# Macaron transformer block: routed experts, causal attention, then routed experts again

A Trainium2 kernel in raw Bass, and a series of changes to it. Each change is traced through the code, then its result is given.

The kernel runs a routed expert layer, causal attention and the same expert layer again over eight sequences of 256 tokens. All engines walk one list of stages from `stage_order`, which weaves normalisation, routing, dispatch, expert matmuls, combination and attention together; PE accumulates in `psS`, `psY` and the two banks of `psM`. Weights and activations are split into high and low float16 parts, with Pool computing the low parts of `w1` and `wsm` from a staging ring `w1s` and from `wsml`. Pool also makes the constants, zeroes the 64 padding columns of `yT` and prefills `vst` with zeros and columns of ones. Ordering across engines comes from counting semaphores such as `zeros_made`, `w1_split`, `wsm_split`, `oh_ready` and `y_taken`, each wait at a threshold fixed when the kernel is built.

## The inputs

The reference program's inputs, by name, type and shape:

~~~text
L0_attn_hidden_states: float32 [8, 256, 128]
L0_attn_Wq: float32 [128, 256]
L0_attn_Wk: float32 [128, 256]
L0_attn_Wv: float32 [128, 128]
L0_attn_Wo: float32 [128, 128]
L0_ffn_Wr: float32 [128, 8]
L0_ffn_W1: float32 [8, 128, 512]
L0_ffn_b1: float32 [8, 512]
L0_ffn_W2: float32 [8, 512, 128]
L0_ffn_b2: float32 [8, 128]
~~~

## The kernel

This version passes the check below. Parts that the changes do not touch are left out, as marked.

~~~python
import concourse.bass as bass
from concourse import mybir
from contextlib import ExitStack
P = 128
B, T, C = 8, 256, 128
E, HID, K_TOP = 8, 512, 2
CAP = int(T / E * 1.25)
HEADS, F, HD = 16, 16, C // 16
TT = T // P
NT = B * TT
GB = 4
NG = B // GB
GT = GB * TT
SLOTS = E * CAP
KT = 3
SP_ = KT * P
GS = GB * CAP
HC = HID // P
NP = B // 2
PT = 2 * T
PTT = 2 * TT
LN_RING = 4
VW = 32
W1_RING = 7
WARM_UP = 64
LN_EPS = 1e-5
DEN_EPS = 1e-5
BIG = 1e30
HEAD_ORDER = [0, 2, 4, 6, 1, 3, 5, 7, 8, 10, 12, 14, 9, 11, 13, 15]
HALF = HEADS // 2
ROWS = 4 * F
LOADS = 6
A_RING = 6
ON_SCALAR = {("dph", 0, 0), ("dph", 0, 1), ("dph", 1, 0), ("dph", 1, 1), ("dpl", 0, 0), ("dpl", 1, 0),
             ("ot", 1, 0), ("v", 1), ("v", 2), ("v", 3), ("v", 6), ("v", 7),
             ("xe", 0), ("xe", 1), ("xe", 3), ("xe", 4), ("xe", 5)}
SPLIT_BEHIND = {("nm", 0, 1): 1, ("c2", 0, 0): 2, ("ps", 0, 0): 1, ("up", 0, 0, 0): 1, ("up", 0, 0, 1): 1,
                ("up", 0, 0, 2): 1, ("up", 0, 0, 3): 1}
MISC = ("wc", "rx", "rl", "bt", "xt", "lg", "ps", "ot", "pw", "dph", "dpl", "yt", "cb", "qk", "v", "ox", "oT", "wo")
def weave(main, *sides):
    behind = [[] for _ in main]
    for start, every, stages in sides:
        for j, stage in enumerate(stages):
            behind[min(int(start + j * every), len(main) - 1)].append(stage)
    out = []
    for entry, extra in zip(main, behind):
        out += entry + extra
    return out
def stage_order():
    def norm(which, pair):
        return [("ln1", which, pair), ("lnx", which, pair), ("ln2", which, pair)]
    def choose(l, g):
        return [("lg", l, g, 1), ("c1", l, g), ("c2", l, g), ("ps", l, g)]
    def spread(l, g):
        return [("sm", l, g), ("pw", l, g)] + [("ot", l, g, i) for i in range(GB)]
    def dispatch(l, g):
        return [(kind, l, g, i) for i in range(GB) for kind in ("dph", "dpl")]
    def combine(l, g):
        cb = [("cb", l, g, i) for i in range(GB)]
        if (l, g) == (1, NG - 1):
            return [("yt", l, g, 1), ("yt", l, g, 2), ("yl", l, g, 1), ("yt", l, g, 3), ("ca", l, g),
                    ("yl", l, g, 2), ("yl", l, g, 3)] + cb
        return [("yt", l, g, 1), ("yt", l, g, 2), ("yl", l, g, 1), ("yl", l, g, 2)] + cb
    def weigh(l, g):
        return [("yt", l, g, 0), ("yl", l, g, 0)]
    def heads(p):
        return [("qk", p, w, c) for w in range(2) for c in range(2)]
    def experts(l, g):
        main = [[("up", l, g, 0)]]
        for e in range(E):
            if e + 1 < E:
                main.append([("up", l, g, e + 1)])
            main.append([("down", l, g, e)])
        return main
    order = [("wc",), ("rx", 0), ("ln1", 0, 0), ("rx", 1), ("ln1", 0, 1), ("warm", 6, 0), ("rl", 0), ("nm", 0, 0),
             ("rl", 1), ("nm", 0, 1), ("warm", 30, 1), ("bt",)]
    c, d = choose(0, 0), dispatch(0, 0)
    order += c[1:3] + [("warm", 10, 2), c[3], ("warm", 8, 3)] + weave([[x] for x in d], (4, 1, norm(0, 2)))
    order += weave(experts(0, 0), (.5, .5, norm(0, 3)), (0, 1, [("xt", 0, 2), ("lg", 0, 1, 0)]), (3.5, 1, [("xt", 0, 3)]),
                   (4.5, 1, choose(0, 1)), (4.5, 2, [("ex", 0, 0), ("ex", 0, 1), ("sq", 0)]),
                   (11, 1, spread(0, 0)[:1]), (8, 1, dispatch(0, 1)), (12, 1, spread(0, 0)[1:4]),
                   (22, 0, [("yt", 0, 0, 0), ("ot", 0, 0, 2), ("yl", 0, 0, 0), ("ot", 0, 0, 3)]))
    order += weave(experts(0, 1), (0, .5, combine(0, 0)), (2.5, 1, norm(1, 0)), (7.5, .5, [("xt", 1, 0)]), (8, .5, heads(0)),
                   (6.5, 2, spread(0, 1)[:1]), (12, 0, [("ld", 0)]), (10.5, .5, spread(0, 1)[1:]), (14, 1, weigh(0, 1)),
                   (10.5, 1, norm(1, 1)), (14.5, 1.5, [("v", 0), ("v", 1), ("xt", 1, 1)]))
    main = []
    for n in range(B * HEADS // 2):
        main.append([("sc",) + divmod(n, HEADS // 2)])
        if n >= 3 and n % 2:
            b, q = divmod((n - 3) // 2, HEADS // 4)
            main[-1] += [("av", b, q)] + ([("xe", b, q // 2)] if q % 2 else [])
    sides = [(1, 1.5, [("ld", 1)]), (0, 1, combine(0, 1)), (1, 1, heads(1)), (5.5, 2, [("v", 2), ("v", 3)]),
             (5, 1, norm(1, 2)), (10.5, 2, [("xt", 1, 2)]), (11.5, 2, heads(2)), (9, 1.5, norm(1, 3)),
             (21, .7, [("xt", 1, 3)]), (23, 2, heads(3))]
    for b in range(B):
        if b >= 2:
            sides.append((8 * (b - 1) - 2.5, 1, [("ld", b)]))
        if b >= 4:
            sides.append((8 * (b - 3) + 2.5, 0, [("v", b)]))
        if b < B - 1:
            sides.append((8 * (b + 1) + 3, 2, [("ox", b), ("oT", b), ("wo", b)]))
    sides += [(26.5, 1.5, norm(2, 0)), (36, 1, [("xt", 2, 0), ("lg", 1, 0, 0)]), (41, 1.5, norm(2, 1)),
              (46, .5, [("xt", 2, 1)]), (48.5, 1, choose(1, 0)), (54, .7, dispatch(1, 0)),
              (58.5, 2, norm(2, 2) + [("ex", 1, 0), ("sq", 1)])]
    order += weave(main, *sides)
# ... lines 106 to 115 left out
def macaron_program(nc, x_in, wq_in, wk_in, wv_in, wo_in, wr_in, w1_in, b1_in, w2_in, b2_in, out):
    f32, f16, i32 = mybir.dt.float32, mybir.dt.float16, mybir.dt.int32
    ALU, ACT, AX = mybir.AluOpType, mybir.ActivationFunctionType, mybir.AxisListType
    ORDER = stage_order()
# ... lines 120 to 127 left out
    def before(stage, kind):
        return count_of[stage].get(kind, 0)
    ctx = ExitStack()
    with ctx:
        def sb(name, shape, dt=f32):
            return ctx.enter_context(nc.sbuf_tensor(name, shape, dt))
        def sem(name):
            return ctx.enter_context(nc.semaphore(name))
# ... lines 136 to 167 left out
        bias_rows = hid[0:E * HC + E, 1, 0, 0:P]
        yT = sb("yT", [P, 2, GB, SP_])
        yp = sb("yp", [P, 2, GB * P])
        y16 = sb("y16", [P, 2, GB, SP_], f16)
# ... lines 172 to 180 left out
        w1s = amat[:, 1:6, :, :].rearrange("p s h c -> p (s h c)")[:, 0:W1_RING * HID].rearrange("p (s c) -> p s c", c=HID)
        vst = sb("vst", [P, 4, TT, HEADS // 2, 2 * VW])
        xy = sb("xy", [P, 2, 2, T])
        den = sb("den", [P, 16, 2])
# ... lines 185 to 197 left out
        psS = ctx.enter_context(nc.psum_tensor("psS", [P, 4, 512], f32))
        psY = ctx.enter_context(nc.psum_tensor("psY", [P, 2, 512], f32))
        psM = ctx.enter_context(nc.psum_tensor("psM", [P, 2, 512], f32))
        scr = nc.dram_tensor("qk_parts", [NP, 2, 2, 2, 2, P, T], f16, kind="Internal").ap()
# ... lines 202 to 207 left out
        eps_made, ones_made, consts_made = sem("eps_made"), sem("ones_made"), sem("consts_made")
        zeros_made = sem("zeros_made")
        wsm_hi, wsm_split = sem("wsm_hi"), sem("wsm_split")
        w1_hi, w1_split = sem("w1_hi"), sem("w1_split")
        bank_ready = [sem(f"bank_ready{c}") for c in range(2)]
# ... lines 213 to 217 left out
        diff_ready, exp_ready = sem("diff_ready"), sem("exp_ready")
        sel_ready, prob_split, oh_ready = sem("sel_ready"), sem("prob_split"), sem("oh_ready")
        h_ready, h_taken = sem("h_ready"), sem("h_taken")
        y_ready, y_taken = sem("y_ready"), sem("y_taken")
# ... lines 222 to 230 left out
        def wait_ready(eng, stage):
            k = item[stage]
            eng.wait_ge(bank_ready[k % 2], k // 2 + 1)
        def wait_taken(eng, stage):
            k = item[stage]
            eng.wait_ge(bank_taken[k % 2], k // 2 + 1)
        def by_scalar(stage):
            return (stage[:2] if stage[0] in ("v", "xe") else stage[:3]) in ON_SCALAR
        def move(eng, dst, src):
            if eng is nc.scalar:
                return eng.activation(dst, src, ACT.Copy)
            return eng.tensor_copy(dst, src)
        def move_out(eng, s):
# ... lines 244 to 251 left out
            elif kind in ("dph", "dpl"):
                _, l, g, i = s
                wait_ready(eng, s)
                move(eng, xe[:, parity(l, g), int(kind == "dpl"), :, i * CAP:(i + 1) * CAP],
                     bank(s)[:, 0:SLOTS].rearrange("p (e c) -> p e c", e=E)).then_inc(taken(s), 1)
            elif kind == "v":
                b = s[1]
                if b < 4:
                    eng.wait_ge(zeros_made, 2)
                if b >= 4:
                    eng.wait_ge(av_done, 4 * (b - 3))
                wait_ready(eng, s)
                v = bank(s)[:, 0:T].rearrange("p (t h a d) -> p t h a d", t=TT, h=HEADS // 2, a=2)
                for a in range(2):
                    c0 = a * (VW + HD)
                    ins = move(eng, vst[:, b % 4, :, :, c0:c0 + HD], v[:, :, :, a, :])
                ins.then_inc(taken(s), 1)
            elif kind == "xe":
# ... lines 270 to 274 left out
        def last_unit(stage):
            return stage[0] == "cb" and stage[1:3] == units[-1]
        def weighted(stage):
            _, l, g, k = stage
            if (l, g) == units[-1] and k >= KT - 1:
                half = k - (KT - 1)
                return KT - 1, slice(half * GB // 2, (half + 1) * GB // 2)
            return k, slice(0, GB)
        def weighted_in(stage):
            k, rows = weighted(stage)
            w = (rows.stop - rows.start) * P
            return (yp[:, nth[stage] % 2, 0:w].rearrange("p (b c) -> p b c", c=C),
                    y16[:, 0, rows, k * P:(k + 1) * P], y16[:, 1, rows, k * P:(k + 1) * P])
        def bank(stage):
            return psS[:, stage[3], :] if last_unit(stage) else psM[:, item[stage] % 2, :]
        def bank16(stage):
            return bank(stage).bitcast(f16)
        def taken(stage):
            return bank_taken[item[stage] % 2]
        def token_parts(which, p):
            if which == 1:
                return xa[:, :, :, :], xTa[:, :, :, :]
            q = slice(PTT * (p % 2), PTT * (p % 2 + 1))
            return xf[:, p // 2, :, q, :], xTf[:, :, q, :]
        def parity(l, g):
            return (l * NG + g) % 2
        WR, WQ, WV = slice(0, 8), (8, 264), 520
        def by_half(row, w, j):
            return row[:, WQ[w] + j * P:WQ[w] + (j + 1) * P].rearrange("p (f a c) -> p f a c", f=F, c=2)
        def from_heads(w, j):
            return wsml[:, WQ[w]:WQ[w] + 256].rearrange("p (a j c f) -> p j f a c", j=2, c=2, f=F)[:, j]
        def in_half(pair):
            return 4 * (pair // 4) + 2 * (pair % 2) + (pair % 4) // 2
# ... lines 308 to 310 left out
            def load_x(c):
                sp.dma_start(x[:, 4 * c:4 * c + 4, :],
                             x_in[2 * c:2 * c + 2].rearrange("b (t p) c -> p (b t) c", p=P)).then_inc(x_loaded[c], 16)
            load_x(0)
            load_x(1)
            sp.dma_start(bias_rows[0:E * HC], b1_in.rearrange("e (h c) -> (e h) c", c=P)).then_inc(bias_loaded, 16)
            sp.dma_start(bias_rows[E * HC:], b2_in).then_inc(bias_loaded, 16)
            for e in range(E):
                if e >= W1_RING:
                    sp.wait_ge(w1_split, e - W1_RING + 1)
                sp.dma_start(w1s[:, e % W1_RING, :], w1_in[e]).then_inc(w1_loaded[e], 16)
                sp.dma_start(w2[:, e, :, :], w2_in[e].rearrange("(h p) c -> p h c", p=P)).then_inc(w2_loaded[e], 16)
                if e in (1, 2):
                    load_x(e + 1)
                elif e == 4:
                    sp.dma_start(wsml[:, 8:264], wq_in).then_inc(wqkv_loaded, 16)
                    sp.dma_start(wsml[:, 264:520], wk_in).then_inc(wqkv_loaded, 16)
                    sp.dma_start(wsml[:, 520:648], wv_in).then_inc(wqkv_loaded, 16)
                    sp.dma_start(wo[:, :], wo_in).then_inc(wo_loaded, 16)
            n_stored = 0
            for s in ORDER:
                if s[0] == "qk":
                    _, p, w, c = s
                    wait_taken(sp, s)
                    sp.dma_start(scr[p, w, c].rearrange("b a r t -> r (b a) t"),
                                 qk16[:, w, c, :, :, :]).then_inc(qk_stored[2 * w + c], 16)
                elif s[0] == "ld":
                    b = s[1]
                    p = b // 2
                    for c in range(4):
                        sp.wait_ge(qk_stored[c], 16 * (p + 1))
                    if b >= 2:
                        sp.wait_ge(s_ready, (b - 1) * HEADS // 2)
                    for j in range(2):
                        row = ROWS * j
                        q, k = scr[p, 0, j, b % 2], scr[p, 1, j, b % 2]
                        q = q.rearrange("a (f h) t -> (a f) (h t)", f=F).unsqueeze(1).broadcast_to([2 * F, 2, HALF * T])
                        k = k.rearrange("a (f h) t -> f a (h t)", f=F)
                        sp.dma_start(stack[row:row + ROWS, b % 2, 0, :, :], q).then_inc(stack_loaded[b % 2], 16)
                        for part in range(2):
                            r = row + 2 * F * part
                            sp.dma_start(stack[r:r + 2 * F, b % 2, 1, :, :], k).then_inc(stack_loaded[b % 2], 16)
                elif s[0] == "cb" and s[1] == 1:
                    _, _, g, i = s
                    wait_taken(sp, s)
                    b = g * GB + i
                    sp.dma_start(out[b].rearrange("(t p) c -> p t c", p=P),
                                 x[:, TT * b:TT * b + TT, :]).then_inc(stored, 16)
                    n_stored += 1
            sp.wait_ge(stored, 16 * n_stored)
        @block.gpsimd
        def _(pool):
            steps = [0]
            def link(ins):
                steps[0] += 1
                ins.then_inc(pool_step, 1)
                pool.wait_ge(pool_step, steps[0])
            pool.memset(eps[:, :], LN_EPS).then_inc(eps_made, 1)
            pool.memset(ident16[:, :], 0.0)
            pool.memset(ones16[:, :], 1.0).then_inc(ones_made, 1)
            pool.iota(iota_i, pattern=[[1, CAP]], base=1, channel_multiplier=0)
            pool.iota(rank_i, pattern=[[-1, E]], base=E, channel_multiplier=0)
            link(pool.memset(ident[:, :], 0.0))
            pool.memset(mean[:, :], 1.0 / P).then_inc(mean_made, 1)
            pool.affine_select(out=ident16[:, :], in_=ident16[:, :], pattern=[[-1, P]], compare_op=ALU.not_equal,
                               fill=1.0, base=0, channel_multiplier=1)
            pool.affine_select(out=ident[:, :], in_=ident[:, :], pattern=[[-1, P]], compare_op=ALU.not_equal,
                               fill=1.0, base=0, channel_multiplier=1)
            pool.affine_select(out=upper16[:, :], in_=ones16[:, :], pattern=[[1, P]], compare_op=ALU.is_gt,
                               fill=0.0, base=0, channel_multiplier=-1)
            pool.tensor_copy(iota[:, :], iota_i)
            pool.tensor_copy(rank[:, :], rank_i).then_inc(consts_made, 1)
            pool.memset(oh[:, :, :, SLOTS:], 0.0)
            pm = pmask[:, :].rearrange("p (b k a e) -> p b k a e", b=GB, k=KT, a=2)
            link(pool.memset(pmask[:, :], 1.0))
            link(pool.affine_select(out=pm, in_=pm, pattern=[[0, GB], [P, KT], [0, 2], [-CAP, E]],
                                    compare_op=ALU.is_ge, fill=0.0, base=0, channel_multiplier=1))
            last = pool.affine_select(out=pm, in_=pm, pattern=[[0, GB], [-P, KT], [0, 2], [CAP, E]],
                                      compare_op=ALU.is_gt, fill=0.0, base=CAP, channel_multiplier=-1)
            last.then_inc(consts_made, 1)
            pool.memset(yT[:, :, :, SLOTS:], 0.0).then_inc(zeros_made, 1)
            for p in range(2):
                pool.wait_ge(first_hi, p + 1)
                parts = token_parts(0, p)[0]
                pool.tensor_tensor(parts[:, 1], xn[:, p], parts[:, 0], ALU.subtract).then_inc(first_split, 1)
            pool.wait_ge(wsm_hi, 1)
            pool.tensor_tensor(wsm[:, 1, WR], wsml[:, WR], wsm[:, 0, WR], ALU.subtract).then_inc(wsm_split, 1)
            for e in range(E):
                pool.wait_ge(w1_hi, e + 1)
                pool.tensor_tensor(w1[:, 1, e, :], w1s[:, e % W1_RING, :], w1[:, 0, e, :], ALU.subtract).then_inc(w1_split, 1)
            pool.wait_ge(wsm_hi, 2)
            for w in range(2):
                for j in range(2):
                    pool.tensor_tensor(by_half(wsm[:, 1, :], w, j), from_heads(w, j), by_half(wsm[:, 0, :], w, j), ALU.subtract)
            pool.tensor_tensor(wsm[:, 1, WV:], wsml[:, WV:], wsm[:, 0, WV:], ALU.subtract).then_inc(wsm_split, 1)
            pool.wait_ge(wsm_split, 2)
            link(pool.memset(vst[:, :, :, :, :], 0.0))
            pool.memset(vst[:, :, :, :, 2 * HD:2 * HD + 1], 1.0)
            pool.memset(vst[:, :, :, :, VW + 2 * HD + 1:VW + 2 * HD + 2], 1.0).then_inc(zeros_made, 1)
            for s in ORDER:
                if s[0] == "sc":
                    n = nth[s]
                    pool.wait_ge(s_taken, n + 1)
                    d = amat[:, n % A_RING, :, 0:2 * P].rearrange("p h (c t) -> p h c t", t=P)
                    pool.affine_select(out=d, in_=d, pattern=[[0, 2], [0, 2], [1, P]], compare_op=ALU.is_ge,
                                       fill=0.0, base=0, channel_multiplier=-1).then_inc(a_ready, 1)
        @block.scalar
        def _(act):
            act.dma_start(wsml[:, WR], wr_in).then_inc(wr_loaded, 16)
            act.wait_ge(eps_made, 1)
            act.activation(warm[:, :], eps[:, :], ACT.Sqrt)
            def split_w1(e):
                act.wait_ge(w1_loaded[e], 16)
                act.activation(w1[:, 0, e, :], w1s[:, e % W1_RING, :], ACT.Copy).then_inc(w1_hi, 1)
            n_w1 = 0
            for s in ORDER:
                kind = s[0]
                n = nth[s]
                if kind == "ln1":
                    act.wait_ge(var_ready, n + 1)
                    act.activation(std[:, n % LN_RING, :], meanvar[:, n % LN_RING, :, 1], ACT.Sqrt,
                                   bias=eps[:, :]).then_inc(std_ready, 1)
                elif kind == "rx":
                    p = s[1]
                    wait_ready(act, s)
                    act.activation(xr[:, p, :], bank(s), ACT.Copy).then_inc(taken(s), 1)
                elif kind == "nm":
                    p = s[2]
                    act.wait_ge(nm_ready, p + 1)
                    for i in range(PTT):
                        ins = act.activation(xn[:, p, i, :], x[:, PTT * p + i, :], ACT.Identity,
                                             bias=nmr[:, p, i:i + 1], scale=rstd[:, p, i:i + 1])
                    ins.then_inc(act_step, 1)
                    act.wait_ge(act_step, p + 1)
                    act.activation(token_parts(0, p)[0][:, 0], xn[:, p], ACT.Copy).then_inc(first_hi, 1)
                elif kind == "bt":
                    wait_ready(act, s)
                    act.activation(biasT[:, :], bank(s)[:, 0:E * HC + E], ACT.Copy).then_inc(taken(s), 1)
                elif kind == "ex":
                    act.wait_ge(sel_ready, n + 1)
                    if n == 0:
                        act.wait_ge(diff_scaled, 1)
                    ld = ldiff[:, parity(*s[1:])]
                    act.activation(ld, ld, ACT.Exp).then_inc(exp_ready, 1)
                elif kind == "sq":
                    act.activation(warm[:, :], eps[:, :], ACT.Sqrt)
                elif by_scalar(s):
                    move_out(act, s)
                elif kind == "up":
                    _, l, g, e = s
                    if n >= 2:
                        act.wait_ge(y_ready, n - 1)
                    if n == 0:
                        wait_taken(act, ("bt",))
                    for c in range(HC):
                        if c % 2 == 0:
                            act.wait_ge(h_ready, 2 * n + c // 2 + 1)
                        ins = act.activation(hid[:, n % 2, c, :], psS[:, 2 * (n % 2) + c // 2, (c % 2) * GS:(c % 2 + 1) * GS],
                                             ACT.Relu, bias=biasT[:, e * HC + c:e * HC + c + 1])
                    ins.then_inc(h_taken, 1)
                elif kind == "down":
                    _, l, g, e = s
                    if n == 0:
                        act.wait_ge(zeros_made, 1)
                    act.wait_ge(y_ready, n + 1)
                    act.activation(yT[:, parity(l, g), :, e * CAP:(e + 1) * CAP],
                                   psY[:, n % 2, 0:GS].rearrange("p (b c) -> p b c", b=GB), ACT.Identity,
                                   bias=biasT[:, E * HC + e:E * HC + e + 1]).then_inc(y_taken, 1)
                elif kind == "yt":
                    _, l, g, k = s
                    wait_taken(act, s)
                    if k == 0 and n:
                        wait_ready(act, ("cb",) + units[units.index((l, g)) - 1] + (GB - 1,))
                    full, hi, _ = weighted_in(s)
                    act.activation(hi, full, ACT.Copy).then_inc(yh_ready, 1)
                elif kind == "qk":
                    _, p, w, c = s
                    wait_ready(act, s)
                    if p:
# ... lines 490 to 515 left out
        def _(dve):
            steps = [0]
            def link(ins):
                steps[0] += 1
                ins.then_inc(dve_step, 1)
                dve.wait_ge(dve_step, steps[0])
            def over_experts(t):
                return t[:, :].unsqueeze(2).broadcast_to([P, GT, E])
            ranks = rank[:, :].unsqueeze(1).broadcast_to([P, GT, E])
            dve.wait_ge(consts_made, 1)
            for s in ORDER:
# ... lines 527 to 532 left out
                elif kind == "rl":
# ... lines 534 to 538 left out
                    if p:
                        wait_taken(dve, s)
                        link(dve.tensor_reduce(lmax[:, :], lg[:, :, :], AX.X, ALU.max))
                        dve.tensor_tensor(ldiff[:, 0], lg[:, :, :], over_experts(lmax), ALU.subtract).then_inc(diff_ready, 1)
                elif kind == "nm":
                    p = s[2]
                    dve.wait_ge(std_ready, p + 1)
                    link(dve.reciprocal(rstd[:, p, :], std[:, p, :]))
                    dve.scalar_tensor_tensor(out=nmr[:, p, :], in0=meanvar[:, p, :, 0], scalar=-1.0, in1=rstd[:, p, :],
                                             op0=ALU.mult, op1=ALU.mult).then_inc(nm_ready, 1)
                elif kind == "ln1":
# ... lines 550 to 555 left out
                    for i in range(PTT):
                        ins = dve.bn_stats(stats[:, n % LN_RING, i, :], x[:, PTT * p + i, :])
                    link(ins)
                    for i in range(PTT):
                        ins = dve.bn_aggr(meanvar[:, n % LN_RING, i, :], stats[:, n % LN_RING, i, :])
                    ins.then_inc(var_ready, 1)
                elif kind == "lnx":
                    _, which, p = s
                    r = nth[("ln1",) + s[1:]] % LN_RING
                    dve.wait_ge(std_ready, nth[("ln1",) + s[1:]] + 1)
                    link(dve.reciprocal(rstd[:, r, :], std[:, r, :]))
                    if n < 2:
                        dve.wait_ge(first_split, n + 1)
                    for i in range(PTT):
                        ins = dve.tensor_scalar(xn[:, n % 2, i, :], x[:, PTT * p + i, :], meanvar[:, r, i, 0:1],
                                                rstd[:, r, i:i + 1], ALU.subtract, ALU.mult)
                    link(ins)
                elif kind == "ln2":
                    _, which, p = s
# ... lines 575 to 577 left out
                    elif which == 2:
                        wait_ready(dve, ("dpl", 0, p // 2, GB - 1))
                    link(dve.tensor_copy(parts[:, 0], xn[:, n % 2]))
                    dve.tensor_tensor(parts[:, 1], xn[:, n % 2], parts[:, 0], ALU.subtract).then_inc(x_split, 1)
                elif kind == "xt":
# ... lines 583 to 586 left out
                elif kind == "lg":
# ... lines 588 to 592 left out
                    if half:
                        wait_taken(dve, s)
                        link(dve.tensor_reduce(lmax[:, :], lg[:, :, :], AX.X, ALU.max))
                        dve.tensor_tensor(ldiff[:, parity(l, g)], lg[:, :, :], over_experts(lmax), ALU.subtract).then_inc(diff_ready, 1)
                elif kind == "c1":
                    ld = ldiff[:, parity(*s[1:])]
                    dve.wait_ge(diff_ready, n + 1)
                    link(dve.scalar_tensor_tensor(out=cand[:, :, :], in0=ld, scalar=0.0, in1=ranks,
                                                  op0=ALU.is_ge, op1=ALU.mult))
                    link(dve.tensor_reduce(cmax[:, :], cand[:, :, :], AX.X, ALU.max))
                    link(dve.tensor_tensor(sel1[:, :, :], cand[:, :, :], over_experts(cmax), ALU.is_equal))
                    link(dve.scalar_tensor_tensor(out=rest[:, :, :], in0=sel1[:, :, :], scalar=-BIG, in1=ld,
                                                  op0=ALU.mult, op1=ALU.add))
                elif kind == "c2":
                    link(dve.tensor_reduce(lmax[:, :], rest[:, :, :], AX.X, ALU.max))
                    link(dve.tensor_tensor(cand[:, :, :], rest[:, :, :], over_experts(lmax), ALU.is_ge))
                    link(dve.tensor_tensor(cand[:, :, :], cand[:, :, :], ranks, ALU.mult))
                    link(dve.tensor_reduce(cmax[:, :], cand[:, :, :], AX.X, ALU.max))
                    link(dve.tensor_tensor(rest[:, :, :], cand[:, :, :], over_experts(cmax), ALU.is_equal))
                    dve.tensor_tensor(sel[:, :, :, :].rearrange("p a b e -> p b a e"),
                                      sel1[:, :, :].rearrange("p (b a) e -> p b a e", a=TT),
# ... lines 614 to 618 left out
                elif kind == "sm":
                    dve.wait_ge(exp_ready, n + 1)
                    lexp = ldiff[:, parity(*s[1:])]
                    link(dve.tensor_reduce(esum[:, :], lexp, AX.X, ALU.add))
                    link(dve.reciprocal(cmax[:, :], esum[:, :]))
                    link(dve.scalar_tensor_tensor(out=prob[:, :, :], in0=lexp, scalar=0.5,
                                                  in1=over_experts(cmax), op0=ALU.mult, op1=ALU.mult))
                    link(dve.tensor_copy(p16[:, :, 0, :], prob[:, :, :]))
                    dve.tensor_tensor(p16[:, :, 1, :], prob[:, :, :], p16[:, :, 0, :], ALU.subtract).then_inc(prob_split, 1)
                elif kind == "ps":
# ... lines 629 to 636 left out
                    for i in range(GB):
                        dve.tensor_tensor(
                            oh[:, parity(*s[1:]), TT * i:TT * i + TT, 0:SLOTS].rearrange("p a (e c) -> p a e c", e=E),
                            iota[:, :].unsqueeze(1).unsqueeze(1).broadcast_to([P, TT, E, CAP]),
                            key[:, :, i, :].unsqueeze(3).broadcast_to([P, TT, E, CAP]),
                            ALU.is_equal).then_inc(oh_ready, 1)
                elif kind == "pw":
                    _, l, g = s
# ... lines 645 to 651 left out
                    wait_taken(dve, s)
                    link(dve.tensor_reduce(pslot[:, parity(l, g), :], pm.rearrange("p (s a) -> p s a", a=2 * E), AX.X, ALU.add))
                elif kind in ("ot", "dph", "dpl", "v", "xe"):
                    if not by_scalar(s):
# ... lines 656 to 681 left out
                elif kind == "ox":
                    wait_ready(dve, s)
                    r = bank(s).rearrange("p (g c) -> p g c", c=VW)
                    link(dve.tensor_scalar(den[:, :, :], r[:, :, 2 * HD:2 * HD + 2], DEN_EPS, None, ALU.add))
                    link(dve.reciprocal(rden[:, :, :], den[:, :, :]))
                    dve.tensor_tensor(onorm[:, :, :].rearrange("p t (g a d) -> p (t g) a d", a=2, d=HD),
                                      r[:, :, 0:2 * HD].rearrange("p g (a d) -> p g a d", a=2),
                                      rden[:, :, :].unsqueeze(3).broadcast_to([P, 16, 2, HD]), ALU.mult).then_inc(taken(s), 1)
                elif kind == "wo":
                    b = s[1]
# ... lines 692 to 695 left out
        def _(pe):
            mm = pe.matmul
            def take_bank(stage):
                k = item[stage]
                if k >= 2:
                    pe.wait_ge(bank_taken[k % 2], k // 2)
            def three(dst, lhs, rhs):
                mm(dst, lhs(0), rhs(0), start=True, stop=False)
                mm(dst, lhs(0), rhs(1), start=False, stop=False)
                return mm(dst, lhs(1), rhs(0), start=False, stop=True)
            def combine_tiles(dst, l, g, i, tiles, opened=False):
                for t in range(TT):
                    for k in tiles:
                        for a in range(2):
                            ins = mm(dst[:, t * P:(t + 1) * P], ohT[:, parity(l, g), i, k, t * P:(t + 1) * P],
                                     y16[:, a, i, k * P:(k + 1) * P], start=(not opened and k + a == 0),
                                     stop=(k == KT - 1 and a == 1 and (t == TT - 1 or not opened)))
                return ins
            pe.wait_ge(ones_made, 1)
            def keep_warm(count):
                for _ in range(count):
                    mm(psS[:, 0, 0:P], ones16[:, :], ones16[:, :], start=True, stop=True)
            keep_warm(WARM_UP)
            pe.wait_ge(consts_made, 1)
            for s in ORDER:
# ... lines 721 to 756 left out
                elif kind == "lg":
                    _, l, g, half = s
                    wait_taken(pe, ("xt", 2 * l, 2 * g + half))
                    if n == 0:
                        pe.wait_ge(wsm_split, 1)
                    for t in range(PTT):
                        for a in range(2):
# ... lines 764 to 788 left out
                elif kind in ("dph", "dpl"):
# ... lines 790 to 792 left out
                    if kind == "dph":
                        pe.wait_ge(oh_ready, nth[("ps",) + s[1:3]] * GB + i + 1)
                    for t in range(TT):
                        last = mm(m[:, 0:SLOTS], xf[:, parity(*s[1:3]), int(kind == "dpl"), TT * i + t, :],
                                  oh[:, parity(*s[1:3]), TT * i + t, 0:SLOTS],
                                  start=(t == 0), stop=(t == TT - 1))
                elif kind == "up":
# ... lines 800 to 828 left out
                elif kind == "yt":
                    _, l, g, k = s
                    pe.wait_ge(y_taken, nth[("down", l, g, min(((k + 1) * P - 1) // CAP, E - 1))] + 1)
                    if n == 0:
                        pe.wait_ge(zeros_made, 1)
                    k, rows = weighted(s)
                    for j, i in enumerate(range(rows.start, rows.stop)):
                        last = pe.transpose(m[:, j * P:(j + 1) * P], yT[:, parity(l, g), i, k * P:(k + 1) * P], ident[:, :])
                elif kind == "ca":
                    pe.wait_ge(yl_ready, nth[("yl",) + s[1:3] + (1,)] + 1)
                    pe.wait_ge(h_taken, before(s, "up"))
                    u = parity(*s[1:3])
                    for i in range(GB):
                        wait_taken(pe, ("ot",) + s[1:3] + (i,))
                        mm(psS[:, i, 0:T], ones16[:, :], oh[:, u, 0:T // (SP_ - SLOTS), SLOTS:], start=True, stop=False)
                        combine_tiles(psS[:, i, :], *s[1:3], i, (0, 1), opened=True)
                elif kind == "cb":
# ... lines 846 to 853 left out
                elif kind == "qk":
                    _, p, w, c = s
                    wait_taken(pe, ("xt", 1, p))
                    if n == 0:
                        pe.wait_ge(wsm_split, 2)
                    o = WQ[w] + c * P
                    last = three(m, lambda a: wsm[:, a, o:o + P],
# ... lines 861 to 884 left out
                elif kind == "av":
# ... lines 886 to 895 left out
                    for st in range(TT):
                        for j in range(4):
                            h = HEAD_ORDER[4 * q + j]
                            col = VW * ((h % 8) // 2)
                            a = amat[:, (2 * n + j // 2) % A_RING, j % 2, :]
                            v = vst[:, b % 4, st, h // 2, VW * (h % 2):VW * (h % 2) + VW]
                            if st == 0:
                                mm(psY[col:col + VW, half, 0:T], v, a[:, P:P + T], start=(q % 2 == 0), stop=False)
                            else:
                                ins = mm(psY[col:col + VW, half, P:T], v, a[:, 0:P], start=False, stop=(q % 2 == 1))
                    ins.then_inc(av_done, 1)
                elif kind == "ox":
# ... lines 908 to 925 left out
INPUTS = ["L0_attn_hidden_states", "L0_attn_Wq", "L0_attn_Wk", "L0_attn_Wv", "L0_attn_Wo",
          "L0_ffn_Wr", "L0_ffn_W1", "L0_ffn_b1", "L0_ffn_W2", "L0_ffn_b2"]
def kernel(**inputs):
# ... lines 929 to 933 left out
    for name in INPUTS:
        a = np.ascontiguousarray(inputs[name])
        arrays[f"in_{name}"] = a
        args.append(nc.dram_tensor(f"in_{name}", a.shape, mybir.dt.from_np(a.dtype), kind="ExternalInput").ap())
    args.append(nc.dram_tensor("out", (B, T, C), mybir.dt.float32, kind="ExternalOutput").ap())
# ... lines 939 to 941 left out
~~~

## The check

Each version is built for the chip and then run in the instruction-level simulator with its race detector on. The run must end, and the outputs must be finite and agree with the reference within bounds. A version can fail by a data race (a PSUM bank conflict among them), a semaphore race, a deadlock, NaN or inf, wrong values, a read of memory that it has not written, or a refusal by the build. The simulator fills memory that was never written with NaN and refuses most reads of bytes that still belong to an earlier tile.

## Change 1, to the kernel above

~~~diff
--- before.py
+++ after.py
@@ -22,7 +22,7 @@
 LN_RING = 4
 VW = 32
 W1_RING = 7
-WARM_UP = 64
+WARM_UP = 24
 LN_EPS = 1e-5
 DEN_EPS = 1e-5
 BIG = 1e30
@@ -389,6 +389,9 @@
                                       compare_op=ALU.is_gt, fill=0.0, base=CAP, channel_multiplier=-1)
             last.then_inc(consts_made, 1)
             pool.memset(yT[:, :, :, SLOTS:], 0.0).then_inc(zeros_made, 1)
+            link(pool.memset(vst[:, :, :, :, :], 0.0))
+            pool.memset(vst[:, :, :, :, 2 * HD:2 * HD + 1], 1.0)
+            pool.memset(vst[:, :, :, :, VW + 2 * HD + 1:VW + 2 * HD + 2], 1.0).then_inc(zeros_made, 1)
             for p in range(2):
                 pool.wait_ge(first_hi, p + 1)
                 parts = token_parts(0, p)[0]
@@ -396,6 +399,8 @@
             pool.wait_ge(wsm_hi, 1)
             pool.tensor_tensor(wsm[:, 1, WR], wsml[:, WR], wsm[:, 0, WR], ALU.subtract).then_inc(wsm_split, 1)
             for e in range(E):
+                if e == 2:
+                    pool.wait_ge(oh_ready, GB)
                 pool.wait_ge(w1_hi, e + 1)
                 pool.tensor_tensor(w1[:, 1, e, :], w1s[:, e % W1_RING, :], w1[:, 0, e, :], ALU.subtract).then_inc(w1_split, 1)
             pool.wait_ge(wsm_hi, 2)
~~~

The change cuts `WARM_UP` to 24, adds an earlier copy of the `vst` fill with its `zeros_made` increment, and makes Pool wait for `oh_ready` before its third `w1` split. Two things are to be checked: whether `oh_ready` can reach `GB` with only two `w1_split` increments made, and whether `zeros_made` at 2 orders each `v` copy after the last memset of `vst`.

At `e == 2` Pool has made two `w1_split` increments, and before them both `first_split` increments and the first `wsm_split`. `("ps", 0, 0)`, whose loop over `range(GB)` makes four `oh_ready` increments, stands in `order` ahead of `("up", 0, 0, 0)`, the first expert stage. SP's wait for `w1_split` is at 7 - 7 + 1 = 1, and `split_w1` waits for `w1_loaded[e]`. The four increments arrive and Pool goes on.

`zeros_made` rises to 1 with the `yT` memset, to 2 with the added fill and to 3 with the kept fill. `("v", 0)` is not in `ON_SCALAR`, so DVE writes `vst[:, 0, ...]` once `eng.wait_ge(zeros_made, 2)` passes, which the added fill satisfies.

`wait_ready` puts that copy behind PE, which passed `pe.wait_ge(wsm_split, 2)` at the first `qk`. The kept `link(pool.memset(vst[:, :, :, :, :], 0.0))` is issued only after that same increment, so this chain stops just short of it. Copy and memset write the same bytes unordered. On a chip too, a memset landing last would erase the values.

Verdict: it fails with a data race.

Result: the version failed with a data race.

~~~text
RaceCondition: Single-core race (core 0)
WRITE(vst) without proper synchronization with prior op WRITE(vst) which is Pool instruction #42, but this WRITE is only synchronized with Pool instructions through #41.
Prior Instruction I-274 :  PL Memset wait:S[wsm_split]>=2 out=[dt.float32@vst_set:[[4096, 128], [1, 4096]]] mode=Const constant=0  update:S[pool_step]++1
Current Instruction I-1449 : DVE TensorCopy wait:S[bank_ready1]>=26 out=[dt.float32@vst_set:[[4096, 128], [64, 16], [1, 8]]] in=[dt.float32@psM_set+512:[[1024, 128], [16, 16], [1, 8]]] 
~~~

## Change 2, to the kernel above

~~~diff
--- before.py
+++ after.py
@@ -389,6 +389,9 @@
                                       compare_op=ALU.is_gt, fill=0.0, base=CAP, channel_multiplier=-1)
             last.then_inc(consts_made, 1)
             pool.memset(yT[:, :, :, SLOTS:], 0.0).then_inc(zeros_made, 1)
+            link(pool.memset(vst[:, :, :, :, :], 0.0))
+            pool.memset(vst[:, :, :, :, 2 * HD:2 * HD + 1], 1.0)
+            pool.memset(vst[:, :, :, :, VW + 2 * HD + 1:VW + 2 * HD + 2], 1.0).then_inc(zeros_made, 1)
             for p in range(2):
                 pool.wait_ge(first_hi, p + 1)
                 parts = token_parts(0, p)[0]
@@ -403,10 +406,6 @@
                 for j in range(2):
                     pool.tensor_tensor(by_half(wsm[:, 1, :], w, j), from_heads(w, j), by_half(wsm[:, 0, :], w, j), ALU.subtract)
             pool.tensor_tensor(wsm[:, 1, WV:], wsml[:, WV:], wsm[:, 0, WV:], ALU.subtract).then_inc(wsm_split, 1)
-            pool.wait_ge(wsm_split, 2)
-            link(pool.memset(vst[:, :, :, :, :], 0.0))
-            pool.memset(vst[:, :, :, :, 2 * HD:2 * HD + 1], 1.0)
-            pool.memset(vst[:, :, :, :, VW + 2 * HD + 1:VW + 2 * HD + 2], 1.0).then_inc(zeros_made, 1)
             for s in ORDER:
                 if s[0] == "sc":
                     n = nth[s]
~~~

The change moves the `vst` fill and its `zeros_made` increment from after the weight splits to just after the `yT` padding memset, and drops Pool's wait for `wsm_split` at 2. Two things are to be checked: whether the bytes of `vst` hold no live data at the earlier point, and whether each `zeros_made` threshold still stands for the memsets its waiter needs.

`vst = sb("vst", ...)` is a tensor of its own; `w1s`, which Pool reads in the weight splits, is a view of `amat`. `vst` is filled by `v` and read by `av`, and the first of these stages, `("v", 0)`, stands behind entry 14 of `experts(0, 1)`. At the new point the zeros and ones are its first contents. The dropped wait held Pool behind its own second split. `qk` keeps `pe.wait_ge(wsm_split, 2)`, and Pool's selects on `amat` wait for `s_taken`, whose scores come through `ld` from those `qk` results.

Pool raises `zeros_made` to 1 with the `yT` memset and to 2 with the last `vst` memset. `down` and `yt` wait for 1, `v` for 2. `link` completes the zero fill before either memset of 1.0. The Trainium skill's GPSIMD Engine Reference has each core take its share of successive instructions in turn, with completion needing all eight cores, so the last increment covers the memset before it. `link` waits on Pool's own count alone, so no circle forms.

Verdict: it passes the check.

Result: the version passed the check.

## Change 3, on top of change 2

~~~diff
--- before.py
+++ after.py
@@ -22,7 +22,7 @@
 LN_RING = 4
 VW = 32
 W1_RING = 7
-WARM_UP = 64
+WARM_UP = 24
 LN_EPS = 1e-5
 DEN_EPS = 1e-5
 BIG = 1e30
@@ -401,6 +401,7 @@
             for e in range(E):
                 pool.wait_ge(w1_hi, e + 1)
                 pool.tensor_tensor(w1[:, 1, e, :], w1s[:, e % W1_RING, :], w1[:, 0, e, :], ALU.subtract).then_inc(w1_split, 1)
+            pool.memset(yT[:, :, :, SLOTS:], 0.0).then_inc(zeros_made, 1)
             pool.wait_ge(wsm_hi, 2)
             for w in range(2):
                 for j in range(2):
~~~

The change cuts `WARM_UP` to 24 and adds a second `pool.memset` of `yT[:, :, :, SLOTS:]`, with a `zeros_made` increment, after the `w1` splits. Two things are to be checked: whether `zeros_made` at 2 still implies that `vst` is filled before the `v` copies, and whether the added memset is ordered against every `yt` transpose that reads the padding of `yT`.

In the version it starts from, Pool raises `zeros_made` to 1 with the `yT` memset and to 2 with the last `vst` memset, both ahead of the weight splits. The added memset comes after the `w1` loop and makes the third increment. `eng.wait_ge(zeros_made, 2)` in `move_out` therefore still stands for a filled `vst`.

The padding of `yT` is columns 320 to 383, and a `yt` stage with `k` 2 transposes columns 256 to 383. `("yt", 0, 0, 2)` waits for `y_taken` at 8, since `min(((k + 1) * P - 1) // CAP, E - 1)` is 7. The `zeros_made` waits before it, in `down` and the first `yt`, are at 1 and met by the first memset.

The eighth `w1_split` increment precedes the added memset and does not cover it. The second `wsm_split` follows it, but `qk` waits for that behind entry 8 of `experts(0, 1)`, while this `yt` stands behind entry 0. Read and write are unordered, a race. Both memsets store 0.0, so a chip would read the same values; the check's race rule is what breaks.

Verdict: it fails with a data race.

Result: the version failed with a data race.

~~~text
RaceCondition: Single-core race (core 0)
READ(yT) without proper synchronization with prior op WRITE(yT) which is Pool instruction #37, but this READ is only synchronized with Pool instructions through #36.
Prior Instruction I-266 :  PL Memset out=[dt.float32@yT_set+320:[[3072, 128], [384, 8], [1, 64]]] mode=Const constant=0  update:S[zeros_made]++1
Current Instruction I-2394 :  PE Matmult wait:S[y_taken]>=8 out=[dt.float32@psM_set+512:[[1024, 128], [1, 128]]] in=[dt.float32@ident_set:[[128, 128], [1, 128]], dt.float32@yT_set+256:[[3072, 128], [1, 128]]] start_tensor_calc=True stop_tensor_calc=True is_transpose=True tile_size=(128, 128) tile_position=(0, 0) 
~~~
